# A change to a kernel

A Trainium2 kernel in raw Bass. Each change is traced through the code before it is run; then its result is given, and at the end why.

## The inputs

From the reference program:

~~~python
kernel_name = 'mk_conv_attn_hybrid_d2_conv_nchw512_r2_9337fd'
~~~

The reference program's inputs, by name, type and shape:

~~~text
x: float32 [4, 256, 32, 32]
L0_conv_gn_weight: float32 [256]
L0_conv_gn_bias: float32 [256]
L0_conv_qkv_w: float32 [768, 256]
L0_conv_qkv_b: float32 [768]
L0_conv_out_w: float32 [256, 256]
L0_conv_out_b: float32 [256]
L1_attn_qW1: float32 [256, 256]
L1_attn_qW2: float32 [256, 256]
L1_attn_kW1: float32 [256, 256]
L1_attn_kW2: float32 [256, 256]
L1_attn_vW1: float32 [256, 256]
L1_attn_vW2: float32 [256, 256]
L1_attn_aWq: float32 [256, 256]
L1_attn_aWk: float32 [256, 256]
L1_attn_aWv: float32 [256, 256]
L1_attn_Wout: float32 [256, 256]
L1_ffn_gate_w: float32 [256, 8]
L1_ffn_w1: float32 [8, 256, 1024]
L1_ffn_b1: float32 [8, 1024]
L1_ffn_w2: float32 [8, 1024, 256]
L1_ffn_b2: float32 [8, 256]
L1_ffn_ln_g: float32 [256]
L1_ffn_ln_b: float32 [256]
~~~

## The kernel

This version passes the check below. Parts that the changes do not touch are left out, as marked.

~~~python
from contextlib import ExitStack
import concourse.bass as bass
from concourse import mybir
P = 128
ALU = mybir.AluOpType
ACT = mybir.ActivationFunctionType
AXX = mybir.AxisListType.X
F32 = mybir.dt.float32
F32R = mybir.dt.float32r
I32 = mybir.dt.int32
PASSES = ((0, 0), (0, 1), (1, 0))
WQ, WK, Q1, K1, V1, AQ, AK, VO, QA, KA, VA, VB = range(12)
DIRECT = 7
def at(turn, per_turn, n):
    return turn * per_turn + n
def hybrid_block_kernel(nc, x, qT, kT, v_w, oT, qk_b, v_b, out_b, gn, W1, W2T, a_qk, a_vT, Wout,
                        gate_w, w1, b1, w2, b2, ln_g, ln_b, out):
    B, C, T = x.shape
    KC = C // P
    NT = T // P
    HALF = 512
    NH = T // HALF
    TOK = B * T
    TILES = TOK // P
    E = gate_w.shape[1]
    FF = w1.shape[2]
    FC = FF // P
    GROUP = C // 32
    STEP = 256
    SUB = STEP // P
    STEPS = TOK * 2 // STEP + E
    COLS = STEPS * SUB
    GN_EPS = LN_EPS = 1e-5
    SKIP = 2 * TOK
# ... lines 35 to 37 left out
    acc_d = nc.dram_tensor("acc_rows", (TOK, C), F32, kind="Internal").ap()
    xf_d = nc.dram_tensor("xf_rows", (TOK, C), F32, kind="Internal").ap()
# ... lines 40 to 44 left out
    with ctx:
        def psum(name, cols):
            return ctx.enter_context(nc.psum_tensor(name, [P, cols], F32))
        def sem(name):
            return ctx.enter_context(nc.semaphore(name))
        def sb(name, shape, dt=F32, scope=ctx):
            return scope.enter_context(nc.sbuf_tensor(name, shape, dt))
        ps = psum("ps", 8 * 512)
        def bank(n, cols=512, count=1):
            return ps[:, n * 512:(n - 1 + count) * 512 + cols]
# ... lines 55 to 61 left out
        def bs(name, shape, dt=F32):
            return sb(name, shape, dt, batch_scope)
# ... lines 64 to 100 left out
        xf = bs("xf", [P, NT, C])
# ... lines 102 to 124 left out
        def rs(name, shape, dt=F32):
            return sb(name, shape, dt, route_scope)
        expert_of = ctx.enter_context(nc.sbuf_tensor("expert_of", [P, STEPS], I32))
        fresh = ctx.enter_context(nc.sbuf_tensor("fresh", [P, STEPS], I32))
# ... lines 129 to 131 left out
        before = rs("before", [P, P])
# ... lines 133 to 170 left out
        def es(name, shape, dt=F32):
            return sb(name, shape, dt, ex_scope)
# ... lines 173 to 190 left out
        S = {}
        def signal(name):
            S[name] = sem(name)
            return S[name]
        pool_held = signal("pool_held")
        sp_held = signal("sp_held")
        c_made = signal("c_made")
        w_in = signal("w_in")
        w_fold = signal("w_fold")
        w_hi = signal("w_hi")
        w_lo = signal("w_lo")
        vo_ready = signal("vo_ready")
        vb_ready = signal("vb_ready")
        x_in = signal("x_in")
        gn_stat = signal("gn_stat")
        gn_mm = signal("gn_mm")
        gn_pow_in = signal("gn_pow_in")
        gn_pow_out = signal("gn_pow_out")
        xn_done = signal("xn_done")
        xn_hi = signal("xn_hi")
        xn_lo = signal("xn_lo")
        pj_mm = signal("pj_mm")
        pj_hi = signal("pj_hi")
        pj_lo = signal("pj_lo")
        s_mm = signal("s_mm")
        s_max = signal("s_max")
        p_exp = signal("p_exp")
        pt_mm = signal("pt_mm")
        pt_hi = signal("pt_hi")
        pt_lo = signal("pt_lo")
        av_mm = signal("av_mm")
        t_done = signal("t_done")
        ln_in = signal("ln_in")
        ln_out = signal("ln_out")
        tn_tok = signal("tn_tok")
        tn_mm = signal("tn_mm")
        tn_hi = signal("tn_hi")
        tn_lo = signal("tn_lo")
        r_mm = signal("r_mm")
        r_act = signal("r_act")
        r_dve = signal("r_dve")
        s2_mm = signal("s2_mm")
        s2_max = signal("s2_max")
        p2_exp = signal("p2_exp")
        p2_hi = signal("p2_hi")
        p2_lo = signal("p2_lo")
        v2_done = signal("v2_done")
        av2_mm = signal("av2_mm")
        added2 = signal("added2")
        tl_in = signal("tl_in")
        tl_out = signal("tl_out")
        tl_own = signal("tl_own")
        x2_done = signal("x2_done")
        xf_norm = signal("xf_norm")
        r_ready = signal("r_ready")
        xf_ready = signal("xf_ready")
        tok_out = signal("tok_out")
        xf_out = signal("xf_out")
        xf_mm = signal("xf_mm")
        xf_col = signal("xf_col")
        g_mm = signal("g_mm")
        u_read = signal("u_read")
        own = signal("own")
        pe_end = signal("pe_end")
        act_end = signal("act_end")
        dve_end = signal("dve_end")
        pool_end = signal("pool_end")
        sp_end = signal("sp_end")
        top_done = signal("top_done")
        exp_done = signal("exp_done")
        rank_mm = signal("rank_mm")
        pick_done = signal("pick_done")
        pick_mm = signal("pick_mm")
        num_done = signal("num_done")
        tables = signal("tables")
        own_r = signal("own_r")
        w1_in = [signal(f"w1_in{n}") for n in range(2)]
        w2_in = [signal(f"w2_in{n}") for n in range(2)]
        b_in = [signal(f"b_in{n}") for n in range(2)]
        ws_act = signal("ws_act")
        ws_dve = signal("ws_dve")
        ws_pool = signal("ws_pool")
        g_in = [signal(f"g_in{n}") for n in range(2)]
        idx_g = signal("idx_g")
        idx_s = signal("idx_s")
        xt_mm = signal("xt_mm")
        xt_hi = signal("xt_hi")
        xt_lo = signal("xt_lo")
        h_mm = signal("h_mm")
        h_act = signal("h_act")
        h_hi = signal("h_hi")
        h_lo = signal("h_lo")
        y_mm = signal("y_mm")
        y_dve = signal("y_dve")
        y_act = signal("y_act")
        added = signal("added")
        y_free = signal("y_free")
        r_in = [signal(f"r_in{n}") for n in range(2)]
        o_mm = signal("o_mm")
        o_act = signal("o_act")
        o_dve = signal("o_dve")
        o_out = [signal(f"o_out{n}") for n in range(2)]
        R = [("u", 0, 0, 0), ("u", 0, 0, 1), ("u", 1, 0, 0), ("u", 1, 0, 1),
             ("u", 0, 1, 0), ("u", 0, 1, 1), ("u", 1, 1, 0), ("u", 1, 1, 1)]
        R += [("p", 0, n, m) for n in range(NH) for m in range(KC)]
        R += [("u", 2, n, m) for n in range(NH) for m in range(KC)]
        R += [("p", 1, n, m) for n in range(NH) for m in range(KC)]
        R += [("v", 2, j, 0) for j in range(NT // 2)]
        RG = len(R)
        R_DVE = [sum(k != "v" for k, *_ in R[:g + 1]) for g in range(RG)]
        RD = R_DVE[-1]
        R_BANKS = (4, 5, 6, 7)
        TN_AT = 3
        GATE_AT = 8
        PE_GN = {12: 0, 16: 1}
        DVE_GN = {8: 0, 14: 1, 18: 2, 19: 3}
        GN_BANK = 1
        ACT_TAIL = {3: (0, 0), 5: (0, 1), 9: (1, 0), 11: (1, 1)}
        DVE_TAIL = {1: (0, 0), 3: (0, 1), 7: (1, 0), 9: (1, 1)}
        block = ctx.enter_context(nc.Block())
        PJ = 12
        def ends(eng, n, semaphores):
            for s in semaphores:
                eng.wait_ge(s, n)
        RAW_IN = 14 * 16
        ROW_IN = 9 * 16
        @block.sync
        def _(sp):
            for n, w in enumerate([qT, kT, W1[0], W1[1], W1[2], a_qk[0], a_qk[1],
                                   v_w, oT, W2T[0], W2T[1], W2T[2], a_vT, Wout]):
                sp.dma_start(raw[:, n, :].rearrange("p (k c) -> p k c", k=KC),
                             w.rearrange("(k p) c -> p k c", p=P)).then_inc(w_in, 16)
                if n == 1:
                    sp.dma_start(xn[:, :, :], x_d[0]).then_inc(x_in, 16)
            sp.dma_start(qk_bias[:, :], qk_b).then_inc(w_in, 16)
            sp.dma_start(gn_aff[:, :], gn).then_inc(w_in, 16)
            sp.dma_start(vb_col[:, :], v_b).then_inc(w_in, 16)
            with nc.allow_non_contiguous_dma(reason="rows read by every partition"):
                sp.dma_start(o_row[:, :], out_b.to_broadcast((P, C))).then_inc(w_in, 16)
                sp.dma_start(g_row[:, :], ln_g.to_broadcast((P, C))).then_inc(w_in, 16)
                sp.dma_start(b_row[:, :], ln_b.to_broadcast((P, C))).then_inc(w_in, 16)
            for k in range(KC):
                sp.dma_start(gate_sb[:, k, :], gate_w[k * P:(k + 1) * P, :]).then_inc(w_in, 16)
            def image(b, last):
                if not last:
                    sp.wait_ge(av_mm, at(b, NT, NT))
                    sp.sem_inc(sp_held, 1)
                    sp.dma_start(xn[:, :, :], x_d[b + 1] if isinstance(b, int) else
                                 x_d[bass.ds(b + 1, 1)].rearrange("b p k t -> (b p) k t")
                                 ).then_inc(x_in, 16)
            def rows_of(b):
                sp.wait_ge(r_ready, at(b, 2, 2))
                sp.sem_inc(sp_held, 1)
                sp.dma_start(acc_t[:, bass.ds(b * NT, NT), :], tok[:, :, :]).then_inc(tok_out, 16)
                sp.wait_ge(xf_ready, at(b, 2, 2))
                sp.sem_inc(sp_held, 1)
                sp.dma_start(xf_t[:, bass.ds(b * NT, NT), :], xf[:, :, :]).then_inc(xf_out, 16)
            image(0, False)
            with sp.Fori(1, B - 1) as b:
                rows_of(b - 1)
                image(b, False)
            rows_of(B - 2)
            rows_of(B - 1)
            sp.wait_ge(tok_out, B * 16)
            sp.wait_ge(xf_out, B * 16)
            sp.sem_inc(sp_end, 1)
            sp.wait_ge(tables, 4)
            ends(sp, 1, (pe_end, act_end, dve_end, pool_end))
            def expert_load(s, n, u, first):
                if not first:
                    sp.wait_ge(ws_act, at(s, 8, -8))
                    sp.sem_inc(sp_held, 1)
                    sp.wait_ge(ws_dve, at(s, 4, -4))
                    sp.sem_inc(sp_held, 1)
                    sp.wait_ge(ws_pool, at(s, 4, -4))
                    sp.sem_inc(sp_held, 1)
                e = sp.value_load(expert_of[0:1, bass.ds(s, 1)], min_val=0, max_val=E - 1)
                def weights():
                    sp.dma_start(w1r[:, n, :].rearrange("p (k f) -> p k f", k=KC),
                                 w1_d[bass.ds(e, 1)].rearrange("e p k f -> (e p) k f")).then_inc(w1_in[n], 16)
                    sp.dma_start(w2r[:, n, :].rearrange("p (f c) -> p f c", f=FC),
                                 w2_d[bass.ds(e, 1)].rearrange("e p f c -> (e p) f c")).then_inc(w2_in[n], 16)
                if first:
                    weights()
                else:
                    with sp.If(sp.value_load(fresh[0:1, bass.ds(s, 1)], min_val=0, max_val=1) == 1):
                        weights()
                    with sp.Else():
                        sp.wait_ge(w1_in[n], at(u, 16, 0))
                        sp.sem_inc(w1_in[n], 16)
                        sp.wait_ge(w2_in[n], at(u, 16, 0))
                        sp.sem_inc(w2_in[n], 16)
                if not first:
                    sp.wait_ge(h_act, at(s, FC, -FC))
                    sp.sem_inc(sp_held, 1)
                    sp.wait_ge(y_dve, at(s, 1, -1))
                    sp.sem_inc(sp_held, 1)
                sp.dma_start(b1t[:, n, :], b1[bass.ds(e, 1)].rearrange("e p f -> (e p) f")
                             ).then_inc(b_in[n], 16)
                sp.dma_start(b2t[:, n, :], b2[bass.ds(e, 1), :].to_broadcast((P, C))).then_inc(b_in[n], 16)
            expert_load(0, 0, 0, True)
            expert_load(1, 1, 0, True)
            with sp.Fori(1, STEPS // 2) as i:
                for n in range(2):
                    expert_load(i * 2 + n, n, i, False)
            sp.wait_ge(added, STEPS * SUB * 16)
            ends(sp, 2, (pe_end, act_end, dve_end))
            G = TILES // 4
            for g in range(2):
                sp.dma_start(rows[:, g % 2, :, :], acc_t[:, 4 * g:4 * g + 4, :]).then_inc(r_in[g % 2], 16)
            def piece(g, n, more):
                sp.wait_ge(o_act, at(g, 1, 1))
                sp.wait_ge(o_dve, at(g, 1, 1))
                b = g // NH
                sp.dma_start(out_d[b, :, :, n * HALF:(n + 1) * HALF],
                             cols_out[:, n, :, :]).then_inc(o_out[n], 16)
                if more:
                    sp.dma_start(rows[:, n, :, :], acc_t[:, bass.ds((g + 2) * 4, 4), :]).then_inc(r_in[n], 16)
            for g in range(G):
                piece(g, g % 2, g + 2 < G)
            for n in range(2):
                sp.wait_ge(o_out[n], G // 2 * 16)
        @block.gpsimd
        def _(pool):
            g = nc.gpsimd
            made = [0]
            def make(ins):
                made[0] += 1
                ins.then_inc(c_made, 1)
            make(g.memset(ident[:, :], 0.0))
            make(g.memset(ones[:, :], 1.0))
            make(g.memset(same_group[:, :], 1.0 / GROUP))
            make(g.memset(minus_half[:, :], -0.5))
            make(g.memset(minus_one[:, :], -1.0))
            pool.wait_ge(c_made, made[0])
            make(g.affine_select(out=ident[:, :], in_=ident[:, :], compare_op=ALU.not_equal, fill=1.0,
                                 base=0, pattern=[[-1, P]], channel_multiplier=1))
            wide = same_group[:, :].rearrange("p (g c) -> p g c", c=GROUP)
            make(g.affine_select(out=wide, in_=wide, compare_op=ALU.is_ge, fill=0.0,
                                 base=0, pattern=[[-GROUP, P // GROUP], [0, GROUP]], channel_multiplier=1))
            pool.wait_ge(c_made, made[0])
            make(g.affine_select(out=wide, in_=wide, compare_op=ALU.is_ge, fill=0.0, base=GROUP - 1,
                                 pattern=[[GROUP, P // GROUP], [0, GROUP]], channel_multiplier=-1))
            assert made[0] == CONSTANTS
            def rsqrt(dst, src):
                return g.tensor_tensor(dst, src, minus_half[:, 0:src.shape[1]], ALU.pow)
            def group_norm(b):
                pool.wait_ge(gn_pow_in, at(b, 1, 1))
                rsqrt(gn_r[:, :], gn_var[:, :]).then_inc(gn_pow_out, 1)
            def first_norm(b):
                for i in range(NT):
                    pool.wait_ge(ln_in, at(b, NT, i + 1))
                    rsqrt(ln_r[:, i:i + 1], ln_eps[:, i:i + 1]).then_inc(ln_out, 1)
            TL_OWN = 8 + 2
            def last_norms(b):
                n = [0]
                def own_step(ins):
                    n[0] += 1
                    ins.then_inc(tl_own, 1)
                    pool.wait_ge(tl_own, at(b, TL_OWN, n[0]))
                def scale(which, h):
                    c = slice(4 * h, 4 * h + 4)
                    pool.wait_ge(tl_in, at(b, 4, 2 * which + h + 1))
                    own_step(rsqrt(tl_r[:, which, c], tl_eps[:, which, c]))
                    own_step(g.tensor_tensor(tl_mr[:, which, c], tl_mv[:, which, c, 0], tl_r[:, which, c], ALU.mult))
                    g.tensor_tensor(tl_nb[:, which, c], tl_mr[:, which, c], minus_one[:, 0:4],
                                    ALU.mult).then_inc(tl_out, 1)
                def stream(h):
                    c = slice(4 * h, 4 * h + 4)
                    pool.wait_ge(x2_done, at(b, 2, h + 1))
                    g.tensor_tensor(tok[:, c, :], tok[:, c, :], x2[:, c, :], ALU.add).then_inc(r_ready, 1)
                def affine(h):
                    c = slice(4 * h, 4 * h + 4)
                    pool.wait_ge(xf_norm, at(b, 2, h + 1))
                    own_step(g.tensor_tensor(xf[:, c, :], xf[:, c, :],
                                             g_row[:, :].unsqueeze(1).to_broadcast((P, 4, C)), ALU.mult))
                    g.tensor_tensor(xf[:, c, :], xf[:, c, :],
                                    b_row[:, :].unsqueeze(1).to_broadcast((P, 4, C)), ALU.add).then_inc(xf_ready, 1)
                scale(0, 0)
                scale(0, 1)
                stream(0)
                scale(1, 0)
                stream(1)
                scale(1, 1)
                affine(0)
                affine(1)
                assert n[0] == TL_OWN
            def image(b, first, last):
                if not first:
                    last_norms(b - 1)
                first_norm(b)
                if not last:
                    group_norm(b + 1)
            group_norm(0)
            image(0, True, False)
            with pool.Fori(1, B - 1) as b:
                image(b, False, False)
            image(B - 1, False, True)
            last_norms(B - 1)
            pool.wait_ge(xf_ready, 2 * B)
            pool.sem_inc(pool_end, 1)
            ends(pool, 1, (pe_end, act_end, dve_end, sp_end))
            g.iota(iota_i[:, :], pattern=[[1, P]], base=0, channel_multiplier=0).then_inc(num_done, 1)
            g.iota(number_i[:, :], pattern=[[P, TILES]], base=1, channel_multiplier=1).then_inc(num_done, 1)
            g.affine_select(out=before[:, :], in_=ones[:, :], compare_op=ALU.is_gt, fill=0.0,
                            base=0, pattern=[[1, P]], channel_multiplier=-1).then_inc(num_done, 1)
            pool.wait_ge(num_done, 3)
            g.tensor_copy(iota[:, :], iota_i[:, :]).then_inc(num_done, 1)
            g.tensor_copy(number[:, :], number_i[:, :]).then_inc(num_done, 1)
            pool.wait_ge(tables, 4)
            def gather(s, n, first):
                if not first:
                    pool.wait_ge(xt_mm, at(s, 1, -1))
                    pool.sem_inc(pool_held, 1)
                g.tensor_copy(now_g[:, n, :], gather_at[:, bass.ds(s * SUB, SUB)]).then_inc(idx_g, 1)
                pool.wait_ge(idx_g, at(s, 1, 1))
                pool.sem_inc(pool_held, 1)
                for h in range(SUB):
                    g.indirect_dma_start(out=xg[:, n, h, :], out_offset=None, in_=xf_d,
                                         in_offset=bass.IndirectOffsetOnAxis(ap=now_g[:, n, h:h + 1], axis=0),
                                         bounds_check=TOK - 1, oob_is_err=True).then_inc(g_in[n], 16)
            def scatter(s, n, first):
                g.tensor_copy(now_s[:, n, :], scatter_at[:, bass.ds(s * SUB, SUB)]).then_inc(idx_s, 1)
                pool.wait_ge(idx_s, at(s, 1, 1))
                pool.wait_ge(y_act, at(s, 1, 1))
                if not first:
                    pool.wait_ge(added, at(s, SUB * 16, 0))
                pool.sem_inc(y_free, 1)
                for h in range(SUB):
                    g.indirect_dma_start(out=acc_d, out_offset=bass.IndirectOffsetOnAxis(
                        ap=now_s[:, n, h:h + 1], axis=0), in_=y_w[:, n, h, :], in_offset=None,
                        bounds_check=TOK - 1, oob_is_err=False, compute_op=ALU.add).then_inc(added, 16)
            def lo_pieces(s, n, u):
                if isinstance(s, int) and s < 2:
                    split_w2(s, n, u)
                    return
                with pool.If(pool.value_load(fresh[0:1, bass.ds(s, 1)], min_val=0, max_val=1) == 1):
                    split_w2(s, n, u)
                with pool.Else():
                    pool.wait_ge(ws_pool, at(s, 4, 0))
                    pool.sem_inc(ws_pool, 4)
            def split_w2(s, n, u):
                pool.wait_ge(w2_in[n], at(u, 16, 16))
                if not (isinstance(s, int) and s < 2):
                    pool.wait_ge(y_mm, at(s, FC, -FC))
                for f in range(4, 8):
                    pool.wait_ge(ws_act, at(s, 8, f + 1))
                    c = slice((2 * (f - 4)) * C, (2 * (f - 4) + 2) * C)
                    g.tensor_tensor(w2s[n][1][:, :, :].rearrange("p f c -> p (f c)")[:, c], w2r[:, n, c],
                                    w2s[n][0][:, :, :].rearrange("p f c -> p (f c)")[:, c].bitcast(F32),
                                    ALU.subtract).then_inc(ws_pool, 1)
            gather(0, 0, True)
            gather(1, 1, True)
            lo_pieces(0, 0, 0)
            def steps(i, first, last):
                for n in range(2):
                    s = i * 2 + n
                    if not last:
                        gather(s + 2, n, False)
                    if not (first and n == 0):
                        scatter(s - 1, 1 - n, first)
                    if not (last and n == 1):
                        lo_pieces(s + 1, 1 - n, (i if n == 0 else i + 1))
            steps(0, True, False)
            with pool.Fori(1, STEPS // 2 - 1) as i:
                steps(i, False, False)
            steps(STEPS // 2 - 1, False, True)
            scatter(STEPS - 1, 1, False)
        @block.scalar
        def _(act):
            a = nc.scalar
            act.wait_ge(w_in, RAW_IN + ROW_IN - 16)
            flat_h = wh[:, :, :, :].rearrange("p w k c -> p w (k c)")
            a.mul(raw[:, 0, :], raw[:, 0, :], C ** -0.5).then_inc(w_hi, 1)
            a.mul(qk_bias[:, 0:KC], qk_bias[:, 0:KC], C ** -0.5).then_inc(w_hi, 1)
            act.wait_ge(w_hi, 1)
            a.copy(flat_h[:, 0:DIRECT, :], raw[:, 0:DIRECT, :]).then_inc(w_hi, 1)
            for n, w in enumerate((VO, QA, KA, VA)):
                act.wait_ge(w_fold, n + 1)
                if w == VA:
                    a.copy(raw_vo[:, :], bank(n)).then_inc(vo_ready, 1)
                a.copy(flat_h[:, w, :], bank(n)).then_inc(w_hi, 1)
            act.wait_ge(w_fold, 5)
            a.copy(flat_h[:, VB, :], bank(4)).then_inc(w_hi, 1)
            def norm_hi(b, k):
                act.wait_ge(xn_done, at(b, KC, k + 1))
                a.copy(xs[0][:, k, :], xn[:, k, :]).then_inc(xn_hi, 1)
            def tail_norm(b, which, h):
                src, dst, ready = ((tok, x2, x2_done), (x2, xf, xf_norm))[which]
                act.wait_ge(tl_out, at(b, 4, 2 * which + h + 1))
                if which and not (isinstance(b, int) and b == 0):
                    act.wait_ge(xf_out, at(b, 16, 0))
                for j in range(4 * h, 4 * h + 4):
                    ins = a.activation(dst[:, j, :], src[:, j, :], ACT.Identity,
                                       bias=tl_nb[:, which, j:j + 1], scale=tl_r[:, which, j:j + 1])
                ins.then_inc(ready, 1)
            def gate_columns(b, h):
                act.wait_ge(xf_mm, at(b, 2, h + 1))
                a.copy(xfT[:, :, h * HALF:(h + 1) * HALF],
                       bank(2 * h, count=2).rearrange("p (k t) -> p k t", k=KC)).then_inc(xf_col, 1)
            def image(b, first, last):
                def w(s, per, n):
                    act.wait_ge(s, at(b, per, n))
                for gi in range(PJ):
                    w(pj_mm, PJ, gi + 1)
                    if gi < 8:
                        q, n, m = gi // 4, gi % 4 // 2, gi % 2
                        dst = (qs, ks)[q][0][:, m, n * HALF:(n + 1) * HALF]
                        a.activation(dst, bank(gi % 4), ACT.Identity,
                                     bias=qk_bias[:, 2 * q + m:2 * q + m + 1]).then_inc(pj_hi, 1)
                    else:
                        j = gi - 8
                        a.copy(vs[0][:, 2 * j:2 * j + 2, :].rearrange("p j c -> p (j c)"),
                               bank(gi % 4)).then_inc(pj_hi, 1)
                    if not first and gi in ACT_TAIL:
                        tail_norm(b - 1, *ACT_TAIL[gi])
                def exp1(i):
                    w(s_max, NT, i + 1)
                    if i >= 2:
                        w(pt_mm, NT, i - 1)
                    a.activation(prob[:, i % 2, :], bank(2 * (i % 2), count=2), ACT.Exp,
                                 bias=neg_max[:, i:i + 1], accum_out=row_sum[:, i:i + 1]).then_inc(p_exp, 1)
                def hi1(i):
                    w(pt_mm, NT, i + 1)
                    if i >= 2:
                        w(av_mm, NT, i - 1)
                    a.copy(pr[0][:, i % 2, :], bank(4, count=2)).then_inc(pt_hi, 1)
                def hi_tn(h):
                    w(tn_mm, 2, h + 1)
                    a.copy(xs[0][:, :, h * HALF:(h + 1) * HALF],
                           bank(2 * h, count=2).rearrange("p (k t) -> p k t", k=KC)).then_inc(tn_hi, 1)
                exp1(0)
                exp1(1)
                for i in range(NT):
                    hi1(i)
                    if i + 2 < NT:
                        exp1(i + 2)
                hi_tn(0)
                n_u = 0
                for gi, (kind, o, n, m) in enumerate(R):
                    w(r_mm, RG, gi + 1)
                    src = bank(R_BANKS[gi % 4])
                    if kind == "u":
                        if n_u >= 2:
                            prior = [j for j in range(gi) if R[j][0] == "u"][-2]
                            w(r_dve, RD, R_DVE[prior])
                        a.activation(prob[:, n_u % 2, 0:HALF], src, ACT.Silu).then_inc(r_act, 1)
                        n_u += 1
                    elif kind == "p":
                        a.copy((qs, ks)[o][0][:, m, n * HALF:(n + 1) * HALF], src).then_inc(r_act, 1)
                    else:
                        a.copy(v32[:, 2 * n:2 * n + 2, :].rearrange("p j c -> p (j c)"), src).then_inc(r_act, 1)
                    if gi == TN_AT - 1:
                        hi_tn(1)
                    if not first and gi in (GATE_AT, GATE_AT + 1):
                        gate_columns(b - 1, gi - GATE_AT)
                def exp2(i):
                    w(s2_max, NT, i + 1)
                    if i >= 2:
                        w(p2_lo, NT, i - 1)
                    a.activation(prob[:, i % 2, :], bank(2 * (i % 2), count=2), ACT.Exp,
                                 bias=neg_max[:, i:i + 1], accum_out=row_sum[:, i:i + 1]).then_inc(p2_exp, 1)
                def hi2(i):
                    w(p2_exp, NT, i + 1)
                    if i >= 2:
                        w(av2_mm, NT, i - 1)
                    a.copy(pr[0][:, i % 2, :], prob[:, i % 2, :]).then_inc(p2_hi, 1)
                for i in range(NT):
                    exp2(i)
                    hi2(i)
                    if not last and i in (3, 4):
                        norm_hi(b + 1, i - 3)
            for k in range(KC):
                norm_hi(0, k)
            image(0, True, False)
            with act.Fori(1, B - 1) as b:
                image(b, False, False)
            image(B - 1, False, True)
            for which in range(2):
                for h in range(2):
                    tail_norm(B - 1, which, h)
            for h in range(2):
                gate_columns(B - 1, h)
            act.wait_ge(xf_col, 2 * B)
            act.sem_inc(act_end, 1)
            act.wait_ge(top_done, 2)
            a.activation(exps[:, :, :], scratch[:, :, :], ACT.Exp).then_inc(exp_done, 1)
            act.wait_ge(tables, 4)
            def w_piece(s, n, u, f):
                first = isinstance(s, int) and s < 2
                if f < 4:
                    if f == 0:
                        act.wait_ge(w1_in[n], at(u, 16, 16))
                        if not first:
                            act.wait_ge(h_mm, at(s, FC, -FC))
                    dst = w1s[n][0][:, :, :].rearrange("p k f -> p (k f)")
                    src = w1r
                else:
                    if f == 4:
                        act.wait_ge(w2_in[n], at(u, 16, 16))
                        if not first:
                            act.wait_ge(y_mm, at(s, FC, -FC))
                    dst = w2s[n][0][:, :, :].rearrange("p f c -> p (f c)")
                    src = w2r
                c = slice((f % 4) * 512, (f % 4 + 1) * 512)
                a.copy(dst[:, c], src[:, n, c]).then_inc(ws_act, 1)
            def x_hi(s, n):
                act.wait_ge(xt_mm, at(s, 1, 1))
                a.copy(xt[n][0][:, :, :].rearrange("p k t -> p (k t)"), bank(6)).then_inc(xt_hi, 1)
            for f in range(8):
                w_piece(0, 0, 0, f)
            x_hi(0, 0)
            def steps(i, first, last):
                for n in range(2):
                    s = i * 2 + n
                    act.wait_ge(b_in[n], at(i, 32, 32))
                    if last and n == 1:
                        chunks(i, n, first, last, False)
                    elif first and n == 0:
                        chunks(i, n, first, last, True)
                    else:
                        with act.If(act.value_load(fresh[0:1, bass.ds(s + 1, 1)], min_val=0, max_val=1) == 1):
                            chunks(i, n, first, last, True)
                        with act.Else():
                            act.wait_ge(ws_act, at(s, 8, 8))
                            act.sem_inc(ws_act, 8)
                            chunks(i, n, first, last, False)
            def chunks(i, n, first, last, split):
                if True:
                    s = i * 2 + n
                    for f in range(FC):
                        gi = n * FC + f
                        act.wait_ge(h_mm, at(i, 2 * FC, gi + 1))
                        if not (first and gi < 4):
                            act.wait_ge(h_lo, at(i, 2 * FC, gi - 3))
                        a.activation(h32[:, gi % 4, :], bank(gi % 4, STEP), ACT.Gelu,
                                     bias=b1t[:, n, f:f + 1]).then_inc(h_act, 1)
                        if split:
                            w_piece(s + 1, 1 - n, (i if n == 0 else i + 1), f)
                        if f == 4 and not (last and n == 1):
                            x_hi(s + 1, 1 - n)
                        if f == 3 and not (first and n == 0):
                            y_scale(s - 1, 1 - n, first)
            def y_scale(s, n, first):
                act.wait_ge(y_dve, at(s, 1, 1))
                if not first:
                    act.wait_ge(y_free, at(s, 1, 0))
                for h in range(SUB):
                    ins = a.activation(y_w[:, n, h, :], y_b[:, h, :], ACT.Copy,
                                       scale=slot_w[:, bass.ds(s * SUB + h, 1)])
                ins.then_inc(y_act, 1)
            steps(0, True, False)
            with act.Fori(1, STEPS // 2 - 1) as i:
                steps(i, False, False)
            steps(STEPS // 2 - 1, False, True)
            y_scale(STEPS - 1, 1, False)
            act.wait_ge(y_act, STEPS)
            act.sem_inc(act_end, 1)
            for gi in range(TILES // 4):
                act.wait_ge(o_mm, gi + 1)
                if gi >= 2:
                    act.wait_ge(o_out[gi % 2], gi // 2 * 16)
                a.copy(cols_out[:, gi % 2, 0, :], bank(2 * (gi % 2))).then_inc(o_act, 1)
        def route(dve, v):
            done = [0]
            def step(ins):
                done[0] += 1
                ins.then_inc(own_r, 1)
            def settle():
                dve.wait_ge(own_r, done[0])
            def wide(a):
                return a.unsqueeze(2).to_broadcast((P, TILES, E))
            for t in range(TILES):
                step(v.max(top8[:, t, :], logits[:, t, :]))
            settle()
            v.tensor_tensor(scratch[:, :, :], logits[:, :, :], wide(top8[:, :, 0]), ALU.subtract).then_inc(top_done, 1)
            for t in range(TILES):
                step(v.max_index(top_i[:, t, :], top8[:, t, :], logits[:, t, :]))
            settle()
            v.tensor_copy(top_f[:, :, :], top_i[:, :, :]).then_inc(top_done, 1)
            dve.wait_ge(top_done, 2)
            dve.wait_ge(num_done, 5)
            experts = iota[:, 0:E].unsqueeze(1).to_broadcast((P, TILES, E))
            for k in range(2):
                step(v.tensor_tensor(is_top[k][:, :, :], wide(top_f[:, :, k]), experts, ALU.is_equal))
            settle()
            v.tensor_tensor(either[:, :, :], is_top[0][:, :, :], is_top[1][:, :, :], ALU.add).then_inc(top_done, 1)
            dve.wait_ge(exp_done, 1)
            step(v.tensor_reduce(zsum[:, :], exps[:, :, :], AXX, ALU.add))
            settle()
            step(v.reciprocal(zinv[:, :], zsum[:, :]))
            for k in range(2):
                settle()
                step(v.tensor_tensor(scratch[:, :, :], exps[:, :, :], is_top[k][:, :, :], ALU.mult))
                settle()
                step(v.tensor_reduce(top_w[k][:, :], scratch[:, :, :], AXX, ALU.add))
                settle()
                step(v.tensor_tensor(top_w[k][:, :], top_w[k][:, :], zinv[:, :], ALU.mult))
            dve.wait_ge(rank_mm, 1)
            tile_n = bank(1, TILES * E).rearrange("p (t e) -> p t e", e=E)
            step(v.memset(prefix[0][:, 0:1, :], 0.0))
            step(v.tensor_copy(prefix[0][:, 1:TILES, :], tile_n[:, 0:TILES - 1, :]))
            src, d = 0, 1
            while d < TILES:
                settle()
                step(v.tensor_copy(prefix[1 - src][:, 0:d, :], prefix[src][:, 0:d, :]))
                step(v.tensor_tensor(prefix[1 - src][:, d:, :], prefix[src][:, d:, :],
                                     prefix[src][:, :TILES - d, :], ALU.add))
                src, d = 1 - src, 2 * d
            settle()
            step(v.tensor_tensor(cnt_f[:, :], prefix[src][:, TILES - 1, :], tile_n[:, TILES - 1, :], ALU.add))
            settle()
            step(v.tensor_scalar(cnt_i[:, :], cnt_f[:, :], float(STEP - 1), None, ALU.add))
            settle()
# ... lines 805 to 866 left out
        def _(dve):
# ... lines 868 to 870 left out
            def step(ins):
                count[0] += 1
                ins.then_inc(own, 1)
            def settle():
                dve.wait_ge(own, before_turn[0] + count[0])
            def settle_aggr():
                settle()
                v.memset(spare[:, :], 0.0)
# ... lines 879 to 896 left out
                def w(s, per, n):
                    dve.wait_ge(s, at(b, per, n))
# ... lines 899 to 927 left out
            def group_apply(b, k):
                v.tensor_scalar(xn[:, k, :], xn[:, k, :], gn_s[:, k:k + 1], gn_t[:, k:k + 1],
                                ALU.mult, ALU.add).then_inc(xn_done, 1)
            def group_lo(b, k):
                dve.wait_ge(xn_hi, at(b, KC, k + 1))
                v.tensor_tensor(xs[1][:, k, :], xn[:, k, :], xs[0][:, k, :].bitcast(F32),
                                ALU.subtract).then_inc(xn_lo, 1)
            def tail_add(b):
                dve.wait_ge(av2_mm, at(b, NT, NT))
                for m in range(4):
                    tile = tok[:, 2 * m:2 * m + 2, :].rearrange("p j c -> p (j c)")
                    ins = v.tensor_tensor(tile, bank(4 + m), tile, ALU.add)
                ins.then_inc(added2, 1)
            def tail_stats(b, which, h):
                if which:
                    dve.wait_ge(x2_done, at(b, 2, h + 1))
                else:
                    dve.wait_ge(added2, at(b, 1, 1))
                src = (tok, x2)[which]
                c = range(4 * h, 4 * h + 4)
                for i in c:
                    step(v.bn_stats(tl_bn[:, which, i, :], src[:, i, :]))
                settle_aggr()
                for i in c:
                    step(v.bn_aggr(tl_mv[:, which, i, :], tl_bn[:, which, i, :]))
                settle()
                v.tensor_scalar(tl_eps[:, which, 4 * h:4 * h + 4], tl_mv[:, which, 4 * h:4 * h + 4, 1], LN_EPS,
                                None, ALU.add).then_inc(tl_in, 1)
            def gate_read(b):
                dve.wait_ge(g_mm, at(b, 1, 1))
                step(v.tensor_copy(logits[:, bass.ds(b * NT, NT), :].rearrange("p t e -> p (t e)"),
                                   bank(0)[:, 0:NT * E]))
            def image(b, first, last):
                def w(s, per, n):
                    dve.wait_ge(s, at(b, per, n))
# ... lines 963 to 981 left out
                def max1(i):
                    w(s_mm, NT, i + 1)
                    v.tensor_reduce(neg_max[:, i:i + 1], bank(2 * (i % 2), count=2), AXX, ALU.max,
                                    negate=True).then_inc(s_max, 1)
                def lo1(i):
                    w(pt_hi, NT, i + 1)
                    v.tensor_tensor(pr[1][:, i % 2, :], bank(4, count=2), pr[0][:, i % 2, :].bitcast(F32),
                                    ALU.subtract).then_inc(pt_lo, 1)
                    step(v.reciprocal(row_inv[:, i:i + 1], row_sum[:, i:i + 1]))
# ... lines 991 to 1005 left out
                def norm1(i):
                    w(ln_out, NT, i + 1)
                    v.tensor_scalar(tn[:, i, :], tok[:, i, :], ln_mv[:, i, 0:1], ln_r[:, i:i + 1],
                                    ALU.subtract, ALU.mult).then_inc(tn_tok, 1)
                def lo_tn(h):
                    w(tn_hi, 2, h + 1)
                    c = slice(h * HALF, (h + 1) * HALF)
                    v.tensor_tensor(xs[1][:, :, c], bank(2 * h, count=2).rearrange("p (k t) -> p k t", k=KC),
                                    xs[0][:, :, c].bitcast(F32), ALU.subtract).then_inc(tn_lo, 1)
# ... lines 1015 to 1053 left out
                def max2(i):
                    w(s2_mm, NT, i + 1)
                    v.tensor_reduce(neg_max[:, i:i + 1], bank(2 * (i % 2), count=2), AXX, ALU.max,
                                    negate=True).then_inc(s2_max, 1)
                def lo2(i):
                    w(p2_hi, NT, i + 1)
                    v.tensor_tensor(pr[1][:, i % 2, :], prob[:, i % 2, :], pr[0][:, i % 2, :].bitcast(F32),
                                    ALU.subtract).then_inc(p2_lo, 1)
                def values2(i):
                    w(p2_exp, NT, i + 1)
                    if i >= 2:
                        w(av2_mm, NT, i - 1)
                    step(v.reciprocal(row_inv[:, i:i + 1], row_sum[:, i:i + 1]))
                    settle()
                    step(v.tensor_scalar(vk[0][:, i % 2, :], v32[:, i, :], row_inv[:, i:i + 1], None, ALU.mult))
                    settle()
                    v.scalar_tensor_tensor(vk[1][:, i % 2, :], v32[:, i, :], row_inv[:, i:i + 1],
                                           vk[0][:, i % 2, :].bitcast(F32), ALU.mult,
                                           ALU.subtract).then_inc(v2_done, 1)
# ... lines 1073 to 1089 left out
            for k in range(KC):
                group_lo(0, k)
            image(0, True, False)
            before_turn[0], count[0] = before_turn[0] + count[0], 0
            start = before_turn[0]
            with dve.Fori(1, B - 1) as b:
                before_turn[0] = at(b - 1, OWN_IMAGE, start)
                image(b, False, False)
                assert count[0] == OWN_IMAGE, count[0]
            before_turn[0], count[0] = start + (B - 2) * OWN_IMAGE, 0
            image(B - 1, False, True)
            tail_add(B - 1)
            for which in range(2):
                for h in range(2):
                    tail_stats(B - 1, which, h)
            gate_read(B - 1)
            settle()
            dve.sem_inc(dve_end, 1)
            ends(dve, 1, (pe_end, act_end, sp_end, pool_end))
            route(dve, v)
            def w_piece(s, n, u, f):
                first = isinstance(s, int) and s < 2
                if f == 0:
                    dve.wait_ge(w1_in[n], at(u, 16, 16))
                    if not first:
                        dve.wait_ge(h_mm, at(s, FC, -FC))
                dve.wait_ge(ws_act, at(s, 8, f + 1))
                c = slice(f * 512, (f + 1) * 512)
                v.tensor_tensor(w1s[n][1][:, :, :].rearrange("p k f -> p (k f)")[:, c], w1r[:, n, c],
                                w1s[n][0][:, :, :].rearrange("p k f -> p (k f)")[:, c].bitcast(F32),
                                ALU.subtract).then_inc(ws_dve, 1)
            def x_lo(s, n):
                dve.wait_ge(xt_hi, at(s, 1, 1))
                v.tensor_tensor(xt[n][1][:, :, :].rearrange("p k t -> p (k t)"), bank(6),
                                xt[n][0][:, :, :].rearrange("p k t -> p (k t)").bitcast(F32),
                                ALU.subtract).then_inc(xt_lo, 1)
            def y_bias(s, n, first):
                dve.wait_ge(y_mm, at(s, FC, FC))
                if not first:
                    dve.wait_ge(y_act, at(s, 1, 0))
                ins = v.tensor_tensor(y_b[:, :, :], bank(4 + n).rearrange("p (h c) -> p h c", h=SUB),
                                      b2t[:, n:n + 1, :].to_broadcast((P, SUB, C)), ALU.add)
                ins.then_inc(y_dve, 1)
# ... lines 1133 to 1135 left out
            def steps(i, first, last):
                for n in range(2):
# ... lines 1138 to 1142 left out
                    else:
                        with dve.If(dve.value_load(fresh[0:1, bass.ds(s + 1, 1)], min_val=0, max_val=1) == 1):
                            chunks(i, n, first, last, True)
                        with dve.Else():
                            dve.wait_ge(ws_dve, at(s, 4, 4))
                            dve.sem_inc(ws_dve, 4)
                            chunks(i, n, first, last, False)
            def chunks(i, n, first, last, split):
# ... lines 1151 to 1172 left out
            dve.wait_ge(y_dve, STEPS)
            dve.sem_inc(dve_end, 1)
            for gi in range(TILES // 4):
                dve.wait_ge(o_mm, gi + 1)
# ... lines 1177 to 1180 left out
        def _(pe):
            t = nc.tensor
            def three(out, left, right, first=True, last=True, **more):
                for n, (l, r) in enumerate(PASSES):
                    ins = t.matmul(out, left[l], right[r], start=first and n == 0, stop=last and n == 2, **more)
                return ins
            def weight(slot, k, m):
                return [w[:, slot, k, m * P:(m + 1) * P] for w in (wh, wl)]
            def weight_row(slot, k):
                return [w[:, slot, k, :] for w in (wh, wl)]
            def fold(n, left, right):
                for m in range(KC):
                    for k in range(KC):
                        ins = t.matmul(bank(n)[:, m * C:(m + 1) * C], left[:, k * C + m * P:k * C + (m + 1) * P],
                                       right[:, k * C:(k + 1) * C], start=(k == 0), stop=(k == KC - 1))
                ins.then_inc(w_fold, 1)
# ... lines 1197 to 1209 left out
            def group_average(b, at_bank, part):
                pe.wait_ge(gn_stat, at(b, 2, part + 1))
                if part == 0:
                    t.matmul(bank(at_bank)[:, 0:2 * KC], same_group[:, :],
                             gn_mv[:, :, :].rearrange("p k s -> p (k s)"),
                             start=True, stop=True).then_inc(gn_mm, 1)
                else:
                    t.matmul(bank(at_bank)[:, 8:8 + KC], same_group[:, :], gn_d2[:, :],
                             start=True, stop=True).then_inc(gn_mm, 1)
            def gate_turn(b):
                pe.wait_ge(xf_ready, at(b, 2, 2))
                for h in range(2):
                    for k in range(KC):
                        for j in range(4):
                            ins = t.transpose(bank(2 * h + k)[:, j * P:(j + 1) * P],
                                              xf[:, 4 * h + j, k * P:(k + 1) * P], ident[:, :])
                    ins.then_inc(xf_mm, 1)
            def gate(b):
                for j in range(NT):
                    if j % 4 == 0:
                        pe.wait_ge(xf_col, at(b, 2, j // 4 + 1))
                    for k in range(KC):
                        ins = t.matmul(bank(0)[:, j * E:(j + 1) * E], xfT[:, k, j * P:(j + 1) * P],
                                       gate_sb[:, k, :], start=(k == 0), stop=(k == KC - 1))
                ins.then_inc(g_mm, 1)
            def image(b, first, last):
                def w(s, per, n):
                    pe.wait_ge(s, at(b, per, n))
# ... lines 1238 to 1257 left out
                def scores(i, rows_of, cols_of, signal_):
                    for n in range(NH):
                        for k in range(KC):
                            ins = three(bank(2 * (i % 2) + n), [a[:, k, i * P:(i + 1) * P] for a in rows_of],
                                        [a[:, k, n * HALF:(n + 1) * HALF] for a in cols_of], k == 0, k == KC - 1)
                    ins.then_inc(signal_, 1)
                def turn1(i):
                    w(p_exp, NT, i + 1)
                    if i >= 1:
                        w(pt_lo, NT, i)
                    for j in range(NT):
                        ins = t.transpose(bank(4, count=2)[:, j * P:(j + 1) * P],
                                          prob[:, i % 2, j * P:(j + 1) * P], ident[:, :])
                    ins.then_inc(pt_mm, 1)
                def mix1(i):
                    if i >= 2:
                        w(t_done, NT, i - 1)
                    for k in range(KC):
                        t.transpose(bank(6 + i % 2)[:, C + k * P:C + (k + 1) * P], xn[:, k, i * P:(i + 1) * P],
                                    ident[:, :])
                    w(pt_lo, NT, i + 1)
                    for j in range(NT):
                        ins = three(bank(6 + i % 2)[:, 0:C], [a[:, i % 2, j * P:(j + 1) * P] for a in pr],
                                    [a[:, j, :] for a in vs], j == 0, j == NT - 1)
                    ins.then_inc(av_mm, 1)
                def turn_tn(h):
                    w(tn_tok, NT, 4 * h + 4)
                    for k in range(KC):
                        for j in range(4):
                            ins = t.transpose(bank(2 * h + k)[:, j * P:(j + 1) * P],
                                              tn[:, 4 * h + j, k * P:(k + 1) * P], ident[:, :])
                    ins.then_inc(tn_mm, 1)
# ... lines 1290 to 1349 left out
                def mix2(i):
                    w(p2_lo, NT, i + 1)
                    w(v2_done, NT, i + 1)
                    if i == 0:
                        w(r_act, RG, RG)
                        w(r_dve, RD, RD)
                    for j in range(NT):
                        ins = three(bank(4 + j // 2)[:, j % 2 * C:(j % 2 + 1) * C],
                                    [a[:, i % 2, j * P:(j + 1) * P] for a in pr],
                                    [a[:, i % 2, :] for a in vk], i == 0 and j % 2 == 0, i == NT - 1,
                                    skip_group_check=True)
                    ins.then_inc(av2_mm, 1)
# ... lines 1362 to 1372 left out
            pe.wait_ge(w_lo, 6)
            image(0, True, False)
            with pe.Fori(1, B - 1) as b:
                image(b, False, False)
            image(B - 1, False, True)
            pe.wait_ge(p2_exp, B * NT)
            gate_turn(B - 1)
            gate(B - 1)
            pe.wait_ge(g_mm, B)
            pe.sem_inc(pe_end, 1)
            pe.wait_ge(top_done, 3)
            pe.wait_ge(num_done, 3)
# ... lines 1385 to 1393 left out
            def x_turn(s, n, u):
                pe.wait_ge(g_in[n], at(u, SUB * 16, SUB * 16))
                if not (isinstance(s, int) and s == 0):
                    pe.wait_ge(xt_lo, at(s, 1, 0))
                for k in range(KC):
                    for h in range(SUB):
                        ins = t.transpose(bank(6)[:, k * STEP + h * P:k * STEP + (h + 1) * P],
                                          xg[:, n, h, k * P:(k + 1) * P], ident[:, :])
                ins.then_inc(xt_mm, 1)
            def first_product(i, s, n, f, new):
                gi = n * FC + f
                if f == 0:
                    pe.wait_ge(xt_lo, at(s, 1, 1))
                    pe.wait_ge(ws_dve, at(s, 4, 4))
                if not (new and gi < 4):
                    pe.wait_ge(h_act, at(i, 2 * FC, gi - 3))
                for k in range(KC):
                    ins = three(bank(gi % 4, STEP), [a[:, k, f * P:(f + 1) * P] for a in w1s[n % 2]],
                                [a[:, k, :] for a in xt[n % 2]], k == 0, k == KC - 1)
                ins.then_inc(h_mm, 1)
# ... lines 1414 to 1427 left out
            AHEAD = 2
# ... lines 1429 to 1431 left out
            def steps(i, first, last):
                for gi in range(2 * FC):
                    n, f = gi // FC, gi % FC
                    s = i * 2 + n
                    if f == 3 and not (last and n == 1):
                        x_turn(s + 1, 1 - n, (i if n == 0 else i + 1))
                    ahead = gi + AHEAD
                    if not (last and ahead >= 2 * FC):
                        na, fa = ahead // FC, ahead % FC
                        first_product(i, i * 2 + na, na, fa, first)
                    second_product(i, s, n, f, first)
# ... lines 1443 to 1446 left out
            pe.wait_ge(y_mm, STEPS * FC)
            pe.sem_inc(pe_end, 1)
            for gi in range(TILES // 4):
                pe.wait_ge(r_in[gi % 2], (gi // 2 + 1) * 16)
# ... lines 1451 to 1460 left out
CONSTANTS = 8
OWN_IMAGE = 102
def kernel(**inputs):
# ... lines 1464 to 1468 left out
    B, C, H, W = x.shape
    def chunks(v):
        return v.reshape(-1, P).T
    qkv_w, qkv_b = a["L0_conv_qkv_w"], a["L0_conv_qkv_b"]
    E, F = a["L1_ffn_b1"].shape
# ... lines 1474 to 1490 left out
    for name, v in args.items():
        v = np.ascontiguousarray(v)
        arrays[f"in_{name}"] = v
        aps[name] = nc.dram_tensor(f"in_{name}", v.shape, mybir.dt.from_np(v.dtype), kind="ExternalInput").ap()
    aps["out"] = nc.dram_tensor("out_tokens", (B, C, H * W), F32, kind="ExternalOutput").ap()
# ... lines 1496 to 1499 left out
~~~

## The check

Each version is built for the chip and then run in the instruction-level simulator with its race detector on. The run must end, and the outputs must be finite and agree with the reference within bounds. A version can fail by a data race, a semaphore race, a deadlock, NaN or inf, wrong values, a read of memory that it has not written, or a refusal by the build. The simulator fills memory that was never written with NaN and refuses most reads of bytes that still belong to an earlier tile.

## Change 1, to the kernel above

~~~diff
--- before.py
+++ after.py
@@ -331,8 +331,11 @@
                 sp.dma_start(b_row[:, :], ln_b.to_broadcast((P, C))).then_inc(w_in, 16)
             for k in range(KC):
                 sp.dma_start(gate_sb[:, k, :], gate_w[k * P:(k + 1) * P, :]).then_inc(w_in, 16)
-            def image(b, last):
+            def image(b, first, last):
                 if not last:
+                    if not first:
+                        sp.wait_ge(xf_out, at(b, 16, 0))
+                        sp.sem_inc(sp_held, 1)
                     sp.wait_ge(av_mm, at(b, NT, NT))
                     sp.sem_inc(sp_held, 1)
                     sp.dma_start(xn[:, :, :], x_d[b + 1] if isinstance(b, int) else
@@ -345,10 +348,10 @@
                 sp.wait_ge(xf_ready, at(b, 2, 2))
                 sp.sem_inc(sp_held, 1)
                 sp.dma_start(xf_t[:, bass.ds(b * NT, NT), :], xf[:, :, :]).then_inc(xf_out, 16)
-            image(0, False)
+            image(0, True, False)
             with sp.Fori(1, B - 1) as b:
                 rows_of(b - 1)
-                image(b, False)
+                image(b, False, False)
             rows_of(B - 2)
             rows_of(B - 1)
             sp.wait_ge(tok_out, B * 16)
@@ -578,8 +581,6 @@
             def tail_norm(b, which, h):
                 src, dst, ready = ((tok, x2, x2_done), (x2, xf, xf_norm))[which]
                 act.wait_ge(tl_out, at(b, 4, 2 * which + h + 1))
-                if which and not (isinstance(b, int) and b == 0):
-                    act.wait_ge(xf_out, at(b, 16, 0))
                 for j in range(4 * h, 4 * h + 4):
                     ins = a.activation(dst[:, j, :], src[:, j, :], ACT.Identity,
                                        bias=tl_nb[:, which, j:j + 1], scale=tl_r[:, which, j:j + 1])
~~~

### Trace

1. The hunks in order.
   - Hunk 1: SP `image` gains a `first` parameter. When neither `last` nor `first` holds, it waits `xf_out` at `at(b, 16, 0)` and increments `sp_held`, before the `av_mm` wait and the `xn` load.
   - Hunk 2: the calls become `image(0, True, False)` and, in the loop, `image(b, False, False)`. `rows_of` is untouched.
   - Hunk 3: ACT `tail_norm` loses `act.wait_ge(xf_out, at(b, 16, 0))`, which guarded the writes to `xf` (which == 1) for every b except 0.

2. Signatures and counts. Both printed SP calls pass three arguments, matching the new signature. `at(b, 16, 0)` is 16b, the full count of the stores of images 0 to b-1. Each store adds 16 through `.then_inc(xf_out, 16)`. The Trainium skill's DMA page says that only the full 16 shows all the data has landed, and that the final count closes the transfer. Image b's store is issued later by the same SP, so it cannot fill the count that SP waits for. No semaphore ambiguity arises here.

3. Can the new SP wait hang? In trip b = 1, SP runs `rows_of(0)`, which waits `xf_ready >= 2` and issues the `xf` store of image 0. Then it waits `xf_out >= 16`, which that store alone supplies. In a middle trip b, `rows_of(b - 1)` has just issued store b-1, bringing the total to 16b. The wait needs only transfers already issued, so no cycle forms. The added `sp_held` increment follows the pattern around it, and no printed line waits on `sp_held`.

4. What did the removed wait protect? `tail_norm(b, 1, h)` writes `xf[:, j, :]` by `a.activation(dst[:, j, :], ...)` while the store of image b-1, `sp.dma_start(xf_t[...], xf[:, :, :])`, may still be reading the same bytes. `xf` is allocated once, `[P, NT, C]`, with no second slot. A write after that read therefore needs `xf_out >= 16b` to be known on ACT.

5. Does the SP wait reach ACT indirectly in the loop? For b = 1, SP waits `xf_out >= 16`, then loads `x_d[2]` into `xn` with `x_in`. The group norm of image 2 processes `xn`, and `group_apply` increments `xn_done`. Its statistics and `x_in` wait are in the left-out lines (group_stats), but consuming the load requires that order. ACT, in `image(1)`, runs `norm_hi(2, k)`, which waits `xn_done` at `at(2, KC, k + 1)`. Only afterwards, in `image(2)`, does it run `tail_norm(1, 1, h)`. Subject to that unseen wait, the chain carries store 0's completion to ACT before `xf` is rewritten.

6. The same chain for a middle b: SP `image(b)` covers stores 0 to b-1, and the load for b+1 precedes `norm_hi(b+1)`, which precedes `tail_norm(b)`. This closes up to b = B-2, whose `tail_norm` runs inside ACT's `image(B - 1, False, True)`. SP's last loop trip is b = B-2 and waits 16(B-2), exactly what is needed.

7. What about b = B-1? ACT ends with `tail_norm(B - 1, which, h)`, which for which == 1 formerly waited 16(B-1), the store of image B-2. SP issues that store in `rows_of(B - 2)` after the loop, and no `image` call follows. The next `xf_out` wait is `sp.wait_ge(xf_out, B * 16)`, after `rows_of(B - 1)`, and that itself follows `xf_ready` of image B-1, so it comes after the ACT writes.

8. Could another semaphore carry the order? Inside `tail_norm`, what remains to ACT is its `tl_out` wait and its own program order.
   - `tl_out` comes from Pool `scale`, which waits `tl_in`. That comes from DVE `tail_stats`, which waits `added2` or `x2_done`.
   - Pool `affine` of image B-2 precedes the store's issue, so it shows the store's source was ready, not that it was read.
   - PE `gate_turn(B-2)` waits `xf_ready`, likewise before the store ends.
   - `tok_out` counts the other transfer. The DMA page says issue on one queue does not order completion, and image B-2's `tok` store is issued before its `xf` store, so even a left-out wait for that `tok` store's `tok_out` count proves nothing about the `xf` store.
   - No printed line carries `xf_out` of store B-2 to ACT.

   The access pair is therefore unordered: the DMA read of `xf` for image B-2 against the ACT write of `xf` for image B-1.

9. Would time hide it? Almost the whole attention of image B-1 lies between them, so values would probably still be right. A race detector that follows semaphores still finds no edge.

10. Weighing: the loop trips close through `x_in` and `xn_done`, and no hang appears. The last image has no prefetch to carry the wait. The forecast is a data race on `xf` at the final `tail_norm`, ahead of any value error.

Verdict before the run: it fails with a data race (chance of passing: 6 in 100).

### Result

The version failed with a data race.

~~~text
RaceCondition: Single-core race (core 0)
WRITE(xf) without proper synchronization with prior op READ(xf) that updates xf_out to 48, but this WRITE only waited on xf_out >= 32. The prior op is SDMA packets on HWDGE queue of SP (qSPDynamicHW) engines 0,1,2,3,4,5,6,7,8,9,10,11,12,13,14,15 (#31 on engine 0).
Prior Instruction I-125 :  SP DMACopy out=[dt.float32@xf_rows_set+524288:[[256, 128], [32768, 8], [1, 256]]] in=[dt.float32@xf_set:[[2048, 128], [256, 8], [1, 256]]] queue=qSPDynamicHW mode=Copy oob_is_err=True cce_op=AluOpType.bypass single_packet=False ant_dge_precooked=True  update:S[xf_out]+=16
Current Instruction I-1729 : ACT Activation wait:S[tl_out]>=15 out=[dt.float32@xf_set:[[2048, 128], [1, 256]]] in=[dt.float32@x2_set:[[2048, 128], [1, 256]], dt.float32@tl_nb_set+8:[[16, 128], [1, 1]], dt.float32@tl_r_set+8:[[16, 128], [1, 1]], 0] func=ActivationFunctionType.Identity 
~~~

## Trying a fix

Step 7 found this fault. The message's `xf_out` 48 is the store of image 2, so B is 4. Its `tl_out>=15` is at(3, 4, 3), the first `xf` write of `tail_norm(B - 1, 1, 0)`. The 32 is SP's last loop wait, reaching ACT indirectly.

~~~diff
--- before.py
+++ after.py
@@ -668,4 +668,5 @@
                 image(b, False, False)
             image(B - 1, False, True)
+            act.wait_ge(xf_out, (B - 1) * 16)
             for which in range(2):
                 for h in range(2):
~~~

ACT now waits for 48, all stores through image 2, before it rewrites `xf`. SP issues that store from image 2's ready signals, so no cycle forms. The fourth store needs `xf_ready` of image 3, which follows this wait, so its increments cannot race. The looped images keep the SP wait, which the reported 32 shows reaching ACT. A small risk remains in left-out lines. Chance of passing: 95 in 100.

The patched version passed the check.

The run confirms that a wait for 48 on ACT closes the reported race and brings no deadlock; the patched version was not run on a chip. The patch cures the fault. It stands one pass earlier than the rule needs: the two calls with `which` 0 write `x2`, not `xf`. For the last image the wait is back on ACT; the move to SP stays for the others.

## Why change 1 failed

Before the change, `act.wait_ge(xf_out, at(b, 16, 0))` stood directly in front of each rewrite of `xf` for every image after the first.

The rule that decides the case is the message's: an engine's write must be ordered after the completion of an earlier DMA that reads the same bytes. The Trainium skill's DMA page gives that order through the full completion count. A chip has no such order either, so a late store could copy rows of image 3 into image 2's place; the work in between makes this improbable (not run).

The trace in hindsight. The forecast was right, by the real cause. Steps 6 and 7 decided it, and both hold; the patched version's pass bears them out.

Step 5 rested on the left-out `x_in` wait and said so. The message credits ACT with the loop's last count, although no printed ACT line of the failing version waits on `xf_out`, so an indirect chain did reach ACT; that it runs through `xn_done` remains likely. Step 9's view of the timing is a guess that no run tests, but its claim that the detector finds no edge is confirmed.

To carry over. When a wait is moved to another engine and reaches the writer only through a prefetch, check the last iteration: where it has no prefetch, its final buffer reuse needs the order by another path, such as a wait of its own.
